# A change to a kernel

A Trainium2 kernel in Tile. Each change is traced through the code before it is run; then its result is given, and at the end why.

## The inputs

From the reference program:

~~~python
kernel_name = 'mk_seq_preln_d1_jaxref_r4_9ed6d1'
_drawn_inputs = setup_inputs
def setup_inputs(seed: int=0):
    np.random.seed(seed)
    _w = jnp.asarray
    def _L0_attn_setup():
        import jax, jax.numpy as jnp
        import numpy as np
        DIM = 256
        HEADS = 16
        DIM_HEAD = 64
        DIM_INNER = HEADS * DIM_HEAD
        def rms_norm(x, gamma):
            eps = 1e-12
            norm = jnp.maximum(jnp.linalg.norm(x, axis=-1, keepdims=True), eps)
            return x / norm * x.shape[-1] ** 0.5 * (gamma + 1.0)
        key = jax.random.key(seed)
        k1, k2, k3 = jax.random.split(key, 3)
        x = jax.random.normal(k1, (2, 512, DIM), dtype=jnp.float32)
        gamma = jnp.zeros((DIM,), dtype=jnp.float32)
        w_qkv = jax.random.normal(k2, (DIM, DIM_INNER * 3), dtype=jnp.float32) * DIM ** (-0.5)
        w_out = jax.random.normal(k3, (DIM_INNER, DIM), dtype=jnp.float32) * DIM_INNER ** (-0.5)
        return {'x': x, 'gamma': gamma, 'w_qkv': w_qkv, 'w_out': w_out}
    _L0_attn_in = _L0_attn_setup()
    def _L0_ffn_setup():
        import jax, jax.numpy as jnp
        import numpy as np
        NUM_EXPERTS = 8
        TOP_K = 2
        key = jax.random.key(seed)
        ks = jax.random.split(key, 4)
        B, S, H, F = (4, 1024, 256, 1024)
        x = jax.random.normal(ks[0], (B, S, H), dtype=jnp.float32)
        router_w = jax.random.normal(ks[1], (H, NUM_EXPERTS), dtype=jnp.float32) * 0.02
        w1 = jax.random.normal(ks[2], (H, F), dtype=jnp.float32) * 0.02
        b1 = jnp.zeros((F,), dtype=jnp.float32)
        w2 = jax.random.normal(ks[3], (F, H), dtype=jnp.float32) * 0.02
        b2 = jnp.zeros((H,), dtype=jnp.float32)
        return {'x': x, 'router_w': router_w, 'w1': w1, 'b1': b1, 'w2': w2, 'b2': b2}
    _L0_ffn_in = _L0_ffn_setup()
    _d = {'L0_attn_x': _L0_attn_in['x'], 'L0_attn_gamma': _L0_attn_in['gamma'], 'L0_attn_w_qkv': _L0_attn_in['w_qkv'], 'L0_attn_w_out': _L0_attn_in['w_out'], 'L0_ffn_router_w': _L0_ffn_in['router_w'], 'L0_ffn_w1': _L0_ffn_in['w1'], 'L0_ffn_b1': _L0_ffn_in['b1'], 'L0_ffn_w2': _L0_ffn_in['w2'], 'L0_ffn_b2': _L0_ffn_in['b2']}
    _x0 = _d['L0_attn_x']
    _d['L0_attn_x'] = jax.random.normal(jax.random.fold_in(jax.random.key(seed), 1), (8, 512, 256), dtype=_x0.dtype)
    del _x0
    return _d
def setup_inputs(seed=0):
    import zlib
    import numpy as np
    out = dict(_drawn_inputs(seed))
    spreads = {'L0_attn_gamma': (0.0, 0.416), 'L0_ffn_b1': (0.0, 0.1), 'L0_ffn_b2': (0.0, 0.1)}
    factors = {'L0_ffn_router_w': 8.0}
    for name, (base, spread) in spreads.items():
        noise = np.random.default_rng([zlib.crc32(name.encode()), seed]).standard_normal(out[name].shape)
        drawn = base * np.exp(spread * noise) if base else spread * noise
        out[name] = jnp.asarray(drawn.astype(out[name].dtype))
    for name, factor in factors.items():
        out[name] = (out[name] * factor).astype(out[name].dtype)
    return out
~~~

## The kernel

This version passes the check below. Parts that the changes do not touch are left out, as marked.

~~~python
from contextlib import ExitStack
from math import log
import concourse.bass as bass
import concourse.tile as tile
from concourse import mybir
from concourse.bass import ts
from concourse.masks import make_identity
from concourse._compat import with_exitstack
F32 = mybir.dt.float32
F32R = mybir.dt.float32r
F16 = mybir.dt.float16
U32 = mybir.dt.uint32
AF = mybir.ActivationFunctionType
ALU = mybir.AluOpType
AX = mybir.AxisListType
PSUM = bass.MemoryType.PSUM
DRAM = bass.MemoryType.DRAM
HEADS = 16
DH = 64
LN_EPS = 1e-5
NORM_EPS = 1e-12
P = 128
KEEP = False
PIN = 127
FREE = 1
RING = 4
SHIFT = 10
VW = 130
class Ordered:
    def __init__(self, tc, engine, on=False):
        self.tc, self.engine, self.on, self.last = tc, engine, on, None
    def __getattr__(self, name):
        method = getattr(self.engine, name)
        def issue(*args, **kw):
            i = method(*args, **kw)
            if self.on:
                if self.last is not None:
                    self.tc.add_manual_dep(
                        i.ins, self.last.name,
                        mybir.DependencyInfo(
                            mybir.DependencyClass.NoSync, mybir.DependencyReason.DATA
# ... lines 42 to 48 left out
    def __init__(self, tc):
        nc = tc.nc
        self.tensor = Ordered(tc, nc.tensor, True)
        self.vector, self.scalar = Ordered(tc, nc.vector), Ordered(tc, nc.scalar)
        self.gpsimd, self.sync = Ordered(tc, nc.gpsimd), Ordered(tc, nc.sync)
    def keep_order(self, on):
        for e in (self.vector, self.scalar, self.gpsimd, self.sync):
            e.on = on
# ... lines 57 to 70 left out
):
    nc = Core(tc)
    nc.keep_order(True)
    B, S, D = x.shape
    INNER = HEADS * DH
    NE = router_w.shape[1]
    NF = w1.shape[1] // P
    NT = S // P
    NC = D // P
    NP = HEADS // 2
    NTA = B * NT
    const = ctx.enter_context(tc.tile_pool(name="const", bufs=1))
    stat = ctx.enter_context(tc.tile_pool(name="stat", bufs=1))
    tiny = ctx.enter_context(tc.tile_pool(name="tiny", bufs=3))
    stage = ctx.enter_context(tc.tile_pool(name="stage", bufs=6))
    dram = ctx.enter_context(tc.tile_pool(name="dram", bufs=1, space=DRAM))
# ... lines 87 to 89 left out
    def load_x(b, queues=(nc.sync,)):
        xs[b] = const.tile([P, NT, D], F32, tag="x", name=f"x{b}", bufs=2)
        for i, q in enumerate(queues):
            rows = ts(i, NT // len(queues))
            q.dma_start(out=xs[b][:, rows, :], in_=xr[b][:, rows, :])
    def staged(name, src, eng, shape=(NC, 512)):
        t = stage.tile([P, *shape], F32, tag="stage", name=name)
        eng.dma_start(out=t, in_=src)
        return t
    wqkv_r = w_qkv.rearrange("(c p) f -> p c f", p=P)
    load_x(0, (nc.sync, nc.scalar))
    gam = const.tile([P, NC], F32, name="gam")
    nc.sync.dma_start(out=gam, in_=gamma.rearrange("(c p) -> p c", p=P))
    raw = {}
    for name, off, eng in (
        ("q0", 0, nc.scalar), ("k0", INNER, nc.sync), ("v0", 2 * INNER, nc.sync),
        ("v1", 2 * INNER + 512, nc.sync), ("q1", 512, nc.sync), ("k1", INNER + 512, nc.sync),
    ):
        raw[name] = staged(f"w_{name}", wqkv_r[:, :, off : off + 512], eng)
    load_x(1)
    w_r = const.tile([P, NC, NE], F32, name="w_r")
    nc.sync.dma_start(out=w_r, in_=router_w.rearrange("(c p) e -> p c e", p=P))
    b_1 = const.tile([P, NF], F32, name="b_1")
    nc.sync.dma_start(out=b_1, in_=b1.rearrange("(c p) -> p c", p=P))
    b_2 = const.tile([P, D], F32, name="b_2")
    nc.sync.dma_start(out=b_2, in_=b2.partition_broadcast(P))
    ident = const.tile([P, P], F32, name="ident")
    make_identity(tc.nc, ident)
    halves = const.tile([P, 2, NT], F32, name="halves")
    nc.vector.memset(halves[:, 0, :], -0.5)
    nc.vector.memset(halves[:, 1, :], 0.5)
    ones = const.tile([P, P], F32R, name="ones")
    nc.vector.memset(ones.bitcast(F32), 1.0)
    gam1 = const.tile([P, NC], F32, name="gam1")
    first = const.tile([P, 1], F32, name="first")
    nc.scalar.activation(first, ones[:, 0:1].bitcast(F32), AF.Exp)
    wqk = [const.tile([P, NC, HEADS, P], F32R, tag=f"big{i}", name=f"wqk{i}") for i in range(2)]
    wr = const.tile([P, NC, 2 * NE], F32R, name="wr")
    def split(hi, lo, src, eng):
        nc.scalar.copy(hi, src)
        eng.tensor_tensor(lo, src, hi.bitcast(F32), ALU.subtract)
    def part_qk(n, half, c):
        hs, cs = slice(half * 8, half * 8 + 8), ts("qk".index(n), DH)
        src = raw[f"{n}{half}"].rearrange("p c (h e) -> p c h e", e=DH)[:, c]
        return wqk[0][:, c, hs, cs], wqk[1][:, c, hs, cs], src
    x2d = [dram.tile([P, NT, D], F32, tag=f"x2_{b}", name=f"x2_{b}") for b in range(B)]
    yTd = [dram.tile([P, NC, 2, S], F32, tag=f"yT_{b}", name=f"yT_{b}") for b in range(B)]
    comb = stat.tile([P, B, NT], F32, name="comb")
    with ExitStack() as att:
        work = att.enter_context(tc.tile_pool(name="work", bufs=1))
        e_p = att.enter_context(tc.tile_pool(name="e", bufs=4))
        hl_p = att.enter_context(tc.tile_pool(name="hl", bufs=2))
        o_p = att.enter_context(tc.tile_pool(name="o", bufs=2))
        ps_a = att.enter_context(tc.tile_pool(name="ps_a", bufs=2, space=PSUM))
        ps_s = att.enter_context(tc.tile_pool(name="ps_s", bufs=2, space=PSUM))
        ps_o = att.enter_context(tc.tile_pool(name="ps_o", bufs=1, space=PSUM))
        ps_m = att.enter_context(tc.tile_pool(name="ps_m", bufs=3, space=PSUM))
        def ring(name):
            return [work.tile([P, S], F32R, tag=f"{name}{r}", name=f"{name}{r}") for r in range(RING)]
        KK, QQ, K1, QL = ring("KK"), ring("QQ"), ring("K1"), ring("QL")
        VT = [work.tile([P, HEADS, VW], F16, tag=f"VT{r}", name=f"VT{r}") for r in range(2 * NT)]
        wv = [work.tile([P, NC, INNER], F32R, tag=f"wv{i}", name=f"wv{i}") for i in range(2)]
        wo = [work.tile([P, NP, D], F32R, tag=f"wo{i}", name=f"wo{i}") for i in range(2)]
        MX = [work.tile([P, 32], F32, tag=f"MX{r}", name=f"MX{r}") for r in range(3)]
        xnT, O, OT, po, hl = {}, {}, {}, {}, {}
        def bank(name):
            return ps_m.tile([P, S], F32, tag="pm", name=name)
        scales, wsq = {}, {}
        def square_wv(c, j):
            if j not in wsq:
                wsq[j] = stage.tile([P, NC, 512], F32R, tag="stage", name=f"wsq{j}")
            nc.scalar.activation(
                wsq[j][:, c, :], raw[f"v{j}"][:, c, :], AF.Square, scale=gam1[:, c : c + 1]
            )
        def sum_wv():
            pn = bank("pn")
            for j in range(NP):
                for c in range(NC):
                    nc.tensor.matmul(
                        pn[:, 2 * j : 2 * j + 2], wsq[j // 4][:, c, ts(j % 4, P)], ones[:, 0:2],
                        start=(c == 0 and j == 0), stop=(c == NC - 1), skip_group_check=True,
                    )
            return pn[:, 0 : 2 * NP].rearrange("p (j two) -> p j two", two=2)[:, :, 0]
        def find_scales(pn):
            v = nc.vector
            n2 = stat.tile([P, NP], F32, name="n2")
            v.tensor_scalar(n2, pn, 1e-30, 1e36, ALU.max, ALU.min)
            u = stat.tile([P, NP], U32, name="u")
            v.tensor_scalar(u, n2.bitcast(U32), 23, None, ALU.logical_shift_right)
            v.tensor_scalar(u, u, 3, None, ALU.add)
            v.tensor_scalar(u, u, 1, None, ALU.logical_shift_right)
            s = stat.tile([P, NP], U32, name="s")
            v.tensor_scalar(s, u, -1, 202, ALU.mult, ALU.add)
            si = stat.tile([P, NP], U32, name="si")
            v.tensor_scalar(si, u, 52, None, ALU.add)
            v.tensor_scalar(s, s, 23, None, ALU.logical_shift_left)
            v.tensor_scalar(si, si, 23, None, ALU.logical_shift_left)
            scales["v"], scales["o"] = s.bitcast(F32), si.bitcast(F32)
        def spread_scales(j, eng):
            dg = stage.tile([P, 4, P], F32R, tag="stage", name=f"dg{j}")
            ps = bank(f"ps{j}")
            for i in range(4):
                k = 4 * j + i
                eng.tensor_scalar(dg[:, i, :], ident, scales["v"][:, k : k + 1], None, ALU.mult)
            for i in range(4):
                nc.tensor.matmul(ps[:, ts(i, P)], ones, dg[:, i, :], start=True, stop=True)
            return ps
        def scale_wv(c, j, ps):
            rv = raw[f"v{j}"][:, c, :]
            nc.vector.tensor_tensor(rv, rv, ps, ALU.mult)
        def split_wv(c, j, eng):
            cols = ts(j, 512)
            split(wv[0][:, c, cols], wv[1][:, c, cols], raw[f"v{j}"][:, c, :], eng)
        raw_o = {}
        def load_wo(j):
            wo_r = w_out.rearrange("(c p) d -> p c d", p=P)
            raw_o[j] = staged(f"w_o{j}", wo_r[:, ts(j, 4), :], nc.sync, (4, D))
        def split_wo(k):
            t = raw_o[k // 4][:, k % 4, :]
            nc.vector.tensor_scalar(t, t, scales["o"][:, k : k + 1], None, ALU.mult)
            split(wo[0][:, k, :], wo[1][:, k, :], t, nc.vector)
        def split_wr():
            hi, lo = wr[:, :, 0:NE], wr[:, :, NE : 2 * NE]
            split(hi, lo, w_r, nc.vector)
        norm1, norm2 = {}, {}
        def new_norm(norm, b, tag):
            norm[b] = [tiny.tile([P, NT], F32, tag=f"{n}{tag}", name=n) for n in ("nm", "ssq")]
        def square(nm, ssq, xt, t):
            sq = e_p.tile([P, D], F32, tag="e", name="sq")
            c = slice(t, t + 1)
            nc.scalar.activation(sq, xt[:, t, :], AF.Square, bias=nm[:, c], accum_out=ssq[:, c])
        def sums1(b, ts_):
            if b not in norm1:
                new_norm(norm1, b, 1)
            nm = norm1[b][0][:, ts_]
            nc.vector.tensor_reduce(nm, xs[b][:, ts_, :], AX.X, ALU.add)
            nc.vector.tensor_scalar_mul(nm, nm, -1.0 / D)
        def scale1(b):
            ssq = norm1[b][1]
            t = tiny.tile([P, 2, NT], F32, tag="pow1", name="pow1")
            nc.vector.tensor_scalar(t[:, 0, :], ssq, 1.0 / D, LN_EPS, ALU.mult, ALU.add)
            nc.vector.tensor_scalar_max(t[:, 1, :], ssq, 1e-30)
            nc.gpsimd.tensor_tensor(t, t, halves, ALU.pow)
            norm1[b] += [t[:, 1, :], t[:, 0, :]]
        def scale1_length(b):
            norm, rstd = norm1[b][2:]
            nc.vector.tensor_mul(norm, norm, rstd)
        def scale1_floor(b):
            nc.vector.tensor_scalar_max(norm1[b][2], norm1[b][2], NORM_EPS)
        def scale1_invert(b):
            nc.vector.reciprocal(norm1[b][2], norm1[b][2])
        def scale1_product(b):
            norm, rstd = norm1[b][2:]
            nc.vector.scalar_tensor_tensor(norm, rstd, float(D) ** 0.5, norm, ALU.mult, ALU.mult)
        SCALE1 = (scale1, scale1_length, scale1_floor, scale1_invert, scale1_product)
        xn = {}
        def normalize(norm, b, t, tag):
            if t == 0:
                xn[tag, b] = work.tile([P, NT, D], F32, tag="xn", name=f"{tag}{b}")
            nm, _, sc = norm[b][:3]
            c = slice(t, t + 1)
            nc.vector.tensor_scalar(
                xn[tag, b][:, t, :], xs[b][:, t, :], nm[:, c], sc[:, c], ALU.add, ALU.mult
            )
        def transpose_x(b, c):
            if c == 0:
                xnT[b] = work.tile([P, NC, 2, S], F32R, tag="xnT", name=f"xnT{b}")
            pt = bank("pt")
            for t in range(NT):
                nc.tensor.transpose(pt[:, ts(t, P)], xn["x", b][:, t, ts(c, P)], ident)
            g = gam1[:, c : c + 1]
            hi, lo = xnT[b][:, c, 0, :], xnT[b][:, c, 1, :]
            return (
                lambda: nc.scalar.activation(hi, pt, AF.Copy, scale=g),
                lambda: nc.vector.scalar_tensor_tensor(
                    lo, pt, g, hi.bitcast(F32), ALU.mult, ALU.subtract
                ),
            )
        PARTS = ((0, 0), (1, 0), (0, 1))
        def make_v(b, t, j):
            pm = bank("pv")
            k = 0
            for c in range(NC):
                for i, m in PARTS:
                    nc.tensor.matmul(
                        pm, xnT[b][:, c, i, ts(t, P)], wv[m][:, c, ts(j, 512)],
                        start=(k == 0), stop=(k == 3 * NC - 1),
                    )
                    k += 1
            vt = VT[(b % 2) * NT + t][:, 8 * j : 8 * j + 8, :]
            src = pm.rearrange("p (h e) -> p h e", e=DH)
            return (
                lambda: nc.scalar.copy(vt[:, :, 0:DH], src),
                lambda: nc.vector.tensor_tensor(
                    vt[:, :, DH + 2 : VW], src, vt[:, :, 0:DH], ALU.subtract
                ),
            )
        def qkv(g):
            b, h = divmod(g, HEADS)
            pm = bank("pqk")
            k = 0
            for c in range(NC):
                for i, m in PARTS:
                    nc.tensor.matmul(
                        pm, wqk[m][:, c, h, :], xnT[b][:, c, i, :],
                        start=(k == 0), stop=(k == 3 * NC - 1),
                    )
                    k += 1
            r = g % RING
            kk, qq, k1, ql = KK[r], QQ[r], K1[r], QL[r]
            def copy(dst, src):
                nc.sync.dma_start(out=dst.bitcast(F32), in_=src.bitcast(F32))
            def high():
                nc.scalar.copy(kk, pm)
                copy(qq[0:DH, :], kk[0:DH, :])
                copy(k1[0:DH, :], kk[DH:P, :])
                copy(qq[DH:P, :], kk[0:DH, :])
            def low():
                nc.vector.tensor_tensor(ql, pm, kk.bitcast(F32), ALU.subtract)
                copy(kk[0:DH, :], ql[DH:P, :])
            return high, low
        def find_max(g, t):
            r = g % RING
            pa = ps_a.tile([P, S], F32, tag="pa", name="pa")
            nc.tensor.matmul(pa, QQ[r][0:DH, ts(t, P)], K1[r][0:DH, :], start=True, stop=True)
            mx = MX[g % len(MX)]
            return lambda: nc.vector.tensor_reduce(
                mx[:, t : t + 1], pa, AX.X, ALU.max, negate=True
            )
        def place_max(g):
            mt = tiny.tile([32, P], F32, tag="mt", name=f"mt{g}")
            for i in range(4):
                nc.vector.transpose(mt[:, ts(i, 32)], MX[g % len(MX)][ts(i, 32), :])
            nc.vector.tensor_scalar_add(mt[0:NT, :], mt[0:NT, :], SHIFT * log(2.0) * DH**0.5)
            dst = QL[g % RING][DH : DH + 1, :].bitcast(F32)
            nc.sync.dma_start(out=dst.rearrange("o (t q) -> o t q", t=NT), in_=mt[0:NT, :])
        def scores(g, c):
            r = g % RING
            ps = ps_s.tile([P, S], F32, tag="ps", name="ps")
# ... lines 329 to 332 left out
            if c == 0:
                hl[g] = [
                    hl_p.tile([P, NT, S], F16, tag=f"e{i}", name=f"e{i}_{g}") for i in range(2)
                ]
            hi, lo = hl[g][0][:, c, :], hl[g][1][:, c, :]
            e = e_p.tile([P, S], F32, tag="e", name="e")
            def exp():
                nc.scalar.activation(e, ps, AF.Exp, scale=DH**-0.5)
                nc.scalar.activation(hi, ps, AF.Exp, scale=DH**-0.5)
            return exp, lambda eng: eng.tensor_tensor(lo, e, hi, ALU.subtract)
        def weigh(g, c):
            b, h = divmod(g, HEADS)
            if c == 0:
                po[g] = ps_o.tile([P, NT, P], F32, tag="po", name=f"po{g}")
# ... lines 347 to 357 left out
        def divide(g):
            h = g % HEADS
            hl.pop(g)
            rden = tiny.tile([P, NT, 1], F32, tag="rden", name="rden")
            nc.vector.reciprocal(rden, po[g][:, :, DH : DH + 1])
            if h % 2 == 0:
                O[g // 2] = o_p.tile([P, NT, P], F32, tag="O", name=f"O{g // 2}")
            nc.vector.tensor_tensor(
                O[g // 2][:, :, ts(h % 2, DH)], po.pop(g)[:, :, 0:DH],
                rden.to_broadcast([P, NT, DH]), ALU.mult,
            )
        def transpose_o(p):
            pt = bank("pot")
            for t in range(NT):
                nc.tensor.transpose(pt[:, ts(t, P)], O[p][:, t, :], ident)
            O.pop(p)
            OT[p] = stage.tile([P, 2, S], F32R, tag="stage", name=f"OT{p}")
            hi, lo = OT[p][:, 0, :], OT[p][:, 1, :]
            return (
                lambda: nc.scalar.copy(hi, pt),
                lambda: nc.vector.tensor_tensor(lo, pt, hi.bitcast(F32), ALU.subtract),
            )
        def project(b, half, t):
            pm = bank("pp")
            k = 0
# ... lines 383 to 396 left out
            def add():
                nc.vector.scalar_tensor_tensor(
                    xt, pm[:, :D], 1.0, xt, ALU.mult, ALU.add, accum_out=nm
                )
                nc.sync.dma_start(out=x2d[b][:, t, :], in_=xt)
                nc.vector.tensor_scalar_mul(nm, nm, -1.0 / D)
            return None, add
        def square1(b, t):
            square(*norm1[b][:2], xs[b], t)
        def square2(b, t):
            square(*norm2[b][:2], xs[b], t)
        def scale2(b):
            t = tiny.tile([P, NT], F32, tag="pow2", name="pow2")
            nc.vector.tensor_scalar(t, norm2[b][1], 1.0 / D, LN_EPS, ALU.mult, ALU.add)
            nc.gpsimd.tensor_tensor(t, t, halves[:, 0, :], ALU.pow)
            norm2[b].append(t)
        yTs, lgT = {}, {}
        def transpose_y(b, c):
# ... lines 415 to 417 left out
            yT = stage.tile([P, 2, S], F32R, tag="stage", name=f"yT{b}_{c}")
            yTs[b, c] = yT
            hi, lo = yT[:, 0, :], yT[:, 1, :]
            def high():
                nc.scalar.copy(hi, py)
                nc.sync.dma_start(out=yTd[b][:, c, 0], in_=hi.bitcast(F32))
            def low():
                nc.vector.tensor_tensor(lo, py, hi.bitcast(F32), ALU.subtract)
                nc.sync.dma_start(out=yTd[b][:, c, 1], in_=lo.bitcast(F32))
            return high, low
        def router_logits(b):
# ... lines 429 to 439 left out
            lgT[b] = e_p.tile([2 * NE, S], F32, tag="e", name="lgT")
            return lambda: nc.scalar.copy(lgT[b], pl[0 : 2 * NE, :]), None
        def transpose_logits(b):
            pr = bank("pr")
            for t in range(NT):
                nc.tensor.transpose(
                    pr[:, ts(t, 2 * NE)], lgT[b][:, ts(t, P)], ident[0 : 2 * NE, 0 : 2 * NE]
                )
            lg = tiny.tile([P, NT, 2 * NE], F32, tag="lg", name="lg")
            lgs[b] = lg
            return None, lambda: nc.vector.tensor_copy(lg, pr[:, 0 : NT * 2 * NE])
        lgs = {}
        def route(b):
            prob = tiny.tile([P, NT, NE], F32, tag="prob", name="prob")
            one = tiny.tile([P, NT, 1], F32, tag="one", name="one")
            best = tiny.tile([P, NT, 8], F32, tag="best", name="best")
            tops, v = best[:, :, 0:2], nc.vector
            ones8 = one.to_broadcast([P, NT, NE])
            def best_of(t):
                v.max(best[:, t, :], prob[:, t, :])
            return [
                lambda: v.tensor_tensor(
                    prob, lgs[b][:, :, 0:NE], lgs[b][:, :, NE : 2 * NE], ALU.add
                ),
                lambda: v.tensor_reduce(one, prob, AX.X, ALU.max),
                lambda: v.tensor_tensor(prob, prob, ones8, ALU.subtract),
                lambda: nc.scalar.activation(prob, prob, AF.Exp),
                lambda: v.tensor_reduce(one, prob, AX.X, ALU.add),
                lambda: v.reciprocal(one, one),
                lambda: v.tensor_tensor(prob, prob, ones8, ALU.mult),
                lambda: [best_of(t) for t in range(NT)],
                lambda: v.tensor_reduce(one, tops, AX.X, ALU.add),
                lambda: v.reciprocal(one, one),
                lambda: v.tensor_tensor(tops, tops, one.to_broadcast([P, NT, 2]), ALU.mult),
                lambda: v.tensor_reduce(comb[:, b, :], tops, AX.X, ALU.add),
            ]
        def both(fn, *args):
            for part in fn(*args):
                if part is not None:
                    part()
        for r in range(len(MX)):
            nc.gpsimd.memset(MX[r], 0.0)
        for r in range(RING):
            nc.gpsimd.memset(K1[r][DH : DH + 1, :].bitcast(F32), 1.0)
        for r in range(2 * NT):
            nc.gpsimd.memset(VT[r][:, :, DH : DH + 2], 1.0)
        for t in range(NT):
            sums1(0, slice(t, t + 1))
            square(*norm1[0], xs[0], t)
        nc.vector.tensor_scalar_add(gam1, gam, 1.0)
        scale1(0)
        for c in range(NC):
            split(*part_qk("q", 0, c), nc.vector)
        for c in range(NC):
            split(*part_qk("k", 0, c), nc.gpsimd)
        for fn in SCALE1[1:]:
            fn(0)
        for t in range(NT):
            normalize(norm1, 0, t, "x")
        for c in range(NC):
            square_wv(c, 0)
        for c in range(NC):
            both(transpose_x, 0, c)
        for c in range(NC):
            square_wv(c, 1)
        both(qkv, 0)
        pn = sum_wv()
        both(qkv, 1)
        find_scales(pn)
        for j in range(2):
            ps = spread_scales(j, nc.vector)
            for c in range(NC):
                scale_wv(c, j, ps)
            for c in range(NC):
                split_wv(c, j, (nc.vector, nc.gpsimd)[c])
        units = {}
        def at(slot, pos, fn, *args):
            units.setdefault((slot, pos), []).append((fn, args))
        bits = ([], [])
        def bit(row, slot, fn, *args):
            bits[row].append((slot, fn, args))
        def take(s, n=1):
            for row in bits:
                for _ in range(n):
                    if row and row[0][0] <= s:
                        _, fn, args = row.pop(0)
                        fn(*args)
        routes = {}
        def route_step(b, k):
            if k == 0:
                routes[b] = route(b)
            routes[b][k]()
        NH = B * HEADS
        for b in range(B):
            s0 = b * HEADS
            for p in range(NP - (b == B - 1)):
                at(s0 + 2 * p + 3, "a", transpose_o, b * NP + p)
            when = ((10, "a"), (10, "b"), (11, "b"), (12, "a"))
            if b == B - 1:
                when = ((12, "b"), (13, "b"), (14, "a"), (14, "b"))
            for t, (slot, pos) in enumerate(when):
                at(s0 + slot, pos, project, b, 0, t)
            for i in range(2 * NT):
                if b == 0:
                    at(-2 + i // 4, "b", make_v, b, i // 2, i % 2)
                else:
                    at(s0 - 3 + (i + 1) // 2, "ba"[i % 2], make_v, b, i // 2, i % 2)
            if b + 1 < B:
                for t, (slot, pos) in enumerate(((18, "a"), (18, "b"), (19, "b"), (20, "a"))):
                    at(s0 + slot, pos, project, b, 1, t)
                    bit(1, s0 + slot + (0.5 if pos == "a" else 1), square2, b, t)
                bit(1, s0 + 20.5, scale2, b)
                for t in range(NT):
                    bit(1, s0 + 20.5, normalize, norm2, b, t, "y")
                if b + 2 < B:
                    bit(1, s0 + 21, load_x, b + 2)
                for c in range(NC):
                    at(s0 + 23 + c, "ba"[c], transpose_y, b, c)
                at(s0 + 24, "b", router_logits, b)
                at(s0 + 26, "a", transpose_logits, b)
                for k in range(12):
                    bit(1, s0 + 26.5, route_step, b, k)
                for t in range(NT):
                    bit(0, s0 + 7, sums1, b + 1, slice(t, t + 1))
                    bit(0, s0 + 7, square1, b + 1, t)
                for fn in SCALE1:
                    bit(0, s0 + 7, fn, b + 1)
                for t in range(NT):
                    bit(0, s0 + 7, normalize, norm1, b + 1, t, "x")
                for c in range(NC):
                    at(s0 + 12, "ab"[c], transpose_x, b + 1, c)
        def run(slot, pos):
            later = []
            for fn, args in units.pop((slot, pos), []):
                parts = fn(*args)
                if slot < 0:
                    finish([parts])
                elif parts:
                    later.append(parts)
            return later
        def finish(later):
            for parts in later:
                for part in parts:
                    if part is not None:
                        part()
        yT, x2, hs, res, ffn_w, ffn_raw = {}, {}, {}, {}, {}, {}
        def load_w(n, j):
            if n not in ffn_w:
                shape = [P, 2, NC, NF * P] if n == 1 else [P, 2, NF, D]
                ffn_w[n] = const.tile(shape, F32R, tag=f"big{n - 1}", name=f"w{n}s")
            if n == 1:
                if j == 0:
                    ffn_raw[n] = work.tile([P, 2, NC, 512], F32, tag="xnT", name="w_1")
                t = ffn_raw[n][:, j]
                src = w1.rearrange("(c p) f -> p c f", p=P)[:, :, ts(j, 512)]
            else:
                pool, tag = ((const, "x"), (work, "xn"))[j]
                bufs = {"bufs": 2} if j == 0 else {}
                t = pool.tile([P, NT, D], F32, tag=tag, name=f"w_2{j}", **bufs)
                src = w2.rearrange("(c p) d -> p c d", p=P)[:, ts(j, 4), :]
            nc.sync.dma_start(out=t, in_=src)
            ffn_raw[n, j] = t
        def split_w(n, j, i, eng):
            w, t = ffn_w[n], ffn_raw[n, j]
            if n == 1:
                split(w[:, 0, i, ts(j, 512)], w[:, 1, i, ts(j, 512)], t[:, i, :], eng)
            else:
                r, q = slice(4 * j + 2 * i, 4 * j + 2 * i + 2), slice(2 * i, 2 * i + 2)
                split(w[:, 0, r, :], w[:, 1, r, :], t[:, q, :], eng)
        def load_y(b):
            yT[b] = []
            if b % 2:
                both_c = work.tile([P, NC, 2, S], F32R, tag="xnT", name=f"y_{b}")
            for c in range(NC):
                if b % 2:
                    t = both_c[:, c]
                else:
                    t = stage.tile([P, 2, S], F32R, tag="stage", name=f"y_{b}_{c}")
                nc.sync.dma_start(out=t.bitcast(F32), in_=yTd[b][:, c])
                yT[b].append(t)
        def load_x2(b):
            x2[b] = hl_p.tile([P, NT, D], F32, tag="e0", name=f"x2s_{b}")
            nc.sync.dma_start(out=x2[b], in_=x2d[b])
        def expand(b, f):
            if f < NT:
                t = work.tile([P, 2, S], F32R, tag=f"VT{b % 2 * NT + f}", name=f"h{b}_{f}")
                hs[b, f] = t[:, 0, :], t[:, 1, :]
            else:
                hs[b, f] = tuple(
                    work.tile([P, S], F32R, tag=f"{n}{f - NT}", name=f"{n}{b}_{f}")
                    for n in (("KK", "QQ"), ("K1", "QL"))[b % 2]
                )
            if f % 2 == 0:
                ph = ps_s.tile([P, S], F32, tag="ps", name="ph")
            else:
                ph = ps_a.tile([P, S], F32, tag="pa", name="ph")
# ... lines 636 to 643 left out
            h = e_p.tile([P, S], F32, tag="e", name="h")
            hi, lo = hs[b, f]
            def gelu():
                for dst in (h, hi):
                    nc.scalar.activation(dst, ph, AF.Gelu_apprx_tanh, bias=b_1[:, f : f + 1])
            return gelu, lambda: nc.vector.tensor_tensor(lo, h, hi.bitcast(F32), ALU.subtract)
        def contract(b, t):
            if t == 0:
                res[b] = hl_p.tile([P, NT, D], F32, tag="e1", name=f"res{b}")
# ... lines 653 to 661 left out
            r = res[b][:, t, :]
            nc.vector.tensor_tensor(r, pf[:, :D], b_2, ALU.add)
            nc.vector.scalar_tensor_tensor(
                r, r, comb[:, b, t : t + 1], x2[b][:, t, :], ALU.mult, ALU.add
            )
            nc.sync.dma_start(out=outr[b][:, t, :], in_=r)
        for j in range(2):
            at(NH - 4, "d", load_w, 1, j)
            at(NH - 4, "d", load_w, 2, j)
        for n in (1, 2):
            for j in range(2):
                for i in range(2):
                    if n == 1:
                        bit(1, NH - 2 + j * 0.5, split_w, n, j, i, nc.vector)
        at(NH - 1, "d", load_y, 0)
        for c in range(NC):
            bit(0, 0, split, *part_qk("q", 1, c), nc.vector)
            bit(0, 0, split, *part_qk("k", 1, c), nc.gpsimd)
        bit(0, 0, split_wr)
        for j in range(2):
            bit(0, 1, load_wo, j)
        for k in range(NP):
            bit(0, 2, split_wo, k)
        for row in bits:
            row.sort(key=lambda item: item[0])
        before, max3 = [], None
        for s in range(-2, NH + 1):
            if s == FREE:
                nc.keep_order(KEEP)
            if s == PIN:
                nc.keep_order(True)
            live = 0 <= s < NH
            ahead = 0 <= s + 2 < NH
            if live:
                exp0, low0 = scores(s, 0)
                exp1, low1 = scores(s, 1)
            if max3:
                max3()
                place_max(s + 1)
            finish(before)
            if live:
                exp0()
            if ahead:
                max0 = find_max(s + 2, 0)
            more = 1 < s + 3 < NH
            if more:
                high_qk, low_qk = qkv(s + 3)
# ... lines 709 to 732 left out
            if ahead:
                max2 = find_max(s + 2, 2)
            if 0 <= s - 1 < NH:
                for c in range(NT):
                    weigh(s - 1, c)
            if live:
                exp3()
                low3(nc.vector if s == NH - 1 else nc.gpsimd)
            if ahead:
                max2()
            take(s + 0.5)
            take(s + 0.5)
            run(s, "d")
            before = run(s, "b")
            if 0 <= s - 1 < NH:
                divide(s - 1)
            max3 = find_max(s + 2, 3) if ahead else None
            take(s + 0.7)
        finish(before)
        take(NH + 9, 99)
        b = B - 1
        tail = []
        for t in range(NT):
            tail += [(split_w, 2, t // 2, t % 2, nc.vector), (both, project, b, 1, t)]
        tail += [(square2, b, t) for t in range(NT)] + [(scale2, b), None, None]
        tail += [(normalize, norm2, b, t, "y") for t in range(NT)] + [None, None]
        for c in range(NC):
            tail += [(both, transpose_y, b, c), None]
        tail += [(both, router_logits, b), None, None, (both, transpose_logits, b), None]
        tail += [(route_step, b, k) for k in range(12)]
        nc.scalar.activation(first, ones[:, 0:1].bitcast(F32), AF.Gelu_apprx_tanh)
        first_rows = expand(0, 0)
        both(transpose_o, NH // 2 - 1)
        finish([first_rows])
        def step(fn, *args):
            fn(*args)
            if tail:
                item = tail.pop(0)
                if item is not None:
                    item[0](*item[1:])
        for bb in range(B + 1):
# ... lines 774 to 784 left out
_INS = [
# ... lines 786 to 788 left out
_OUTS = [((8, 512, 256), "float32")]
def kernel(**inputs):
# ... lines 791 to 796 left out
    arrays, args = {}, []
    for name in _INS:
        a = _np.ascontiguousarray(inputs[name])
        arrays[f"in_{name}_dram"] = a
        args.append(
            nc.dram_tensor(
# ... lines 803 to 805 left out
    for i, (shape, dtype) in enumerate(_OUTS):
        dt = _mybir.dt.from_np(_np.dtype(dtype))
        args.append(nc.dram_tensor(f"out_{i}_dram", shape, dt, kind="ExternalOutput").ap())
# ... lines 809 to 814 left out
~~~

## The check

Each version is built for the chip and then run in the instruction-level simulator with its race detector on. The run must end, and the outputs must be finite and agree with the reference within bounds. A version can fail by a data race, a semaphore race, a deadlock, NaN or inf, wrong values, a read of memory that it has not written, or a refusal by the build. The simulator fills memory that was never written with NaN and refuses most reads of bytes that still belong to an earlier tile. Tile gives a tile its slot at its first write; tiles of one tag take their slots in the order in which the code first writes them, while other ready work may be reordered; a deadlock over slots is found when the kernel is built. The race detector takes semaphore waits and drains, with what follows from them, as order. Queue order serves between TensorE's matmuls and transposes, except in the row-tile case below; on another engine it does not order a compute instruction's write after an earlier compute instruction's read, whatever the distance. It also counts as data races, when nothing orders them, two engines on one PSUM bank and 32-partition quadrant, reads included; two matmuls from different row tiles of one tiling mode into one bank and quadrant; and two Pool instructions in which different Q7 cores both read or both write the same 16 partitions, the cores being counted from each operand's start partition. A wait on an engine's compute instruction covers its earlier compute instructions. Most reads of SBUF or PSUM bytes last written under another tensor's name are refused, padding included.

## Change 1, to the kernel above

~~~diff
--- before.py
+++ after.py
@@ -22,7 +22,9 @@
 P = 128
 KEEP = False
 PIN = 127
-FREE = 1
+FREE = 3
+V1 = 3
+WARM = 40
 RING = 4
 SHIFT = 10
 VW = 130
@@ -106,13 +108,13 @@
         ("v1", 2 * INNER + 512, nc.sync), ("q1", 512, nc.sync), ("k1", INNER + 512, nc.sync),
     ):
         raw[name] = staged(f"w_{name}", wqkv_r[:, :, off : off + 512], eng)
-    load_x(1)
     w_r = const.tile([P, NC, NE], F32, name="w_r")
-    nc.sync.dma_start(out=w_r, in_=router_w.rearrange("(c p) e -> p c e", p=P))
     b_1 = const.tile([P, NF], F32, name="b_1")
-    nc.sync.dma_start(out=b_1, in_=b1.rearrange("(c p) -> p c", p=P))
     b_2 = const.tile([P, D], F32, name="b_2")
-    nc.sync.dma_start(out=b_2, in_=b2.partition_broadcast(P))
+    def load_small():
+        nc.sync.dma_start(out=w_r, in_=router_w.rearrange("(c p) e -> p c e", p=P))
+        nc.sync.dma_start(out=b_1, in_=b1.rearrange("(c p) -> p c", p=P))
+        nc.sync.dma_start(out=b_2, in_=b2.partition_broadcast(P))
     ident = const.tile([P, P], F32, name="ident")
     make_identity(tc.nc, ident)
     halves = const.tile([P, 2, NT], F32, name="halves")
@@ -122,12 +124,14 @@
     nc.vector.memset(ones.bitcast(F32), 1.0)
     gam1 = const.tile([P, NC], F32, name="gam1")
     first = const.tile([P, 1], F32, name="first")
+    cold = const.tile([P, 256], F16, name="cold")
+    nc.gpsimd.memset(cold, 0.0)
     nc.scalar.activation(first, ones[:, 0:1].bitcast(F32), AF.Exp)
     wqk = [const.tile([P, NC, HEADS, P], F32R, tag=f"big{i}", name=f"wqk{i}") for i in range(2)]
     wr = const.tile([P, NC, 2 * NE], F32R, name="wr")
     def split(hi, lo, src, eng):
         nc.scalar.copy(hi, src)
-        eng.tensor_tensor(lo, src, hi.bitcast(F32), ALU.subtract)
+        return lambda: eng.tensor_tensor(lo, src, hi.bitcast(F32), ALU.subtract)
     def part_qk(n, half, c):
         hs, cs = slice(half * 8, half * 8 + 8), ts("qk".index(n), DH)
         src = raw[f"{n}{half}"].rearrange("p c (h e) -> p c h e", e=DH)[:, c]
@@ -161,56 +165,59 @@
             nc.scalar.activation(
                 wsq[j][:, c, :], raw[f"v{j}"][:, c, :], AF.Square, scale=gam1[:, c : c + 1]
             )
-        def sum_wv():
-            pn = bank("pn")
-            for j in range(NP):
+        def sum_wv(j):
+            pn = bank(f"pn{j}")
+            for i in range(4):
                 for c in range(NC):
                     nc.tensor.matmul(
-                        pn[:, 2 * j : 2 * j + 2], wsq[j // 4][:, c, ts(j % 4, P)], ones[:, 0:2],
-                        start=(c == 0 and j == 0), stop=(c == NC - 1), skip_group_check=True,
+                        pn[:, 2 * i : 2 * i + 2], wsq[j][:, c, ts(i, P)], ones[:, 0:2],
+                        start=(c == 0 and i == 0), stop=(c == NC - 1), skip_group_check=True,
                     )
-            return pn[:, 0 : 2 * NP].rearrange("p (j two) -> p j two", two=2)[:, :, 0]
-        def find_scales(pn):
+            return None, lambda: find_scales(j, pn[:, 0:8].rearrange("p (i two) -> p i two", two=2))
+        def find_scales(j, pn):
             v = nc.vector
-            n2 = stat.tile([P, NP], F32, name="n2")
-            v.tensor_scalar(n2, pn, 1e-30, 1e36, ALU.max, ALU.min)
-            u = stat.tile([P, NP], U32, name="u")
+            n2 = stat.tile([P, 4], F32, name=f"n2_{j}")
+            v.tensor_scalar(n2, pn[:, :, 0], 1e-30, 1e36, ALU.max, ALU.min)
+            u = stat.tile([P, 4], U32, name=f"u_{j}")
             v.tensor_scalar(u, n2.bitcast(U32), 23, None, ALU.logical_shift_right)
             v.tensor_scalar(u, u, 3, None, ALU.add)
             v.tensor_scalar(u, u, 1, None, ALU.logical_shift_right)
-            s = stat.tile([P, NP], U32, name="s")
+            s = stat.tile([P, 4], U32, name=f"s_{j}")
             v.tensor_scalar(s, u, -1, 202, ALU.mult, ALU.add)
-            si = stat.tile([P, NP], U32, name="si")
+            si = stat.tile([P, 4], U32, name=f"si_{j}")
             v.tensor_scalar(si, u, 52, None, ALU.add)
             v.tensor_scalar(s, s, 23, None, ALU.logical_shift_left)
             v.tensor_scalar(si, si, 23, None, ALU.logical_shift_left)
-            scales["v"], scales["o"] = s.bitcast(F32), si.bitcast(F32)
-        def spread_scales(j, eng):
-            dg = stage.tile([P, 4, P], F32R, tag="stage", name=f"dg{j}")
+            scales[j] = s.bitcast(F32), si.bitcast(F32)
+        diag = {}
+        def place_scales(j):
+            diag[j] = stage.tile([P, 4, P], F32R, tag="stage", name=f"dg{j}")
+            for i in range(4):
+                nc.scalar.activation(
+                    diag[j][:, i, :], ident, AF.Copy, scale=scales[j][0][:, i : i + 1]
+                )
+        def spread_scales(j):
             ps = bank(f"ps{j}")
             for i in range(4):
-                k = 4 * j + i
-                eng.tensor_scalar(dg[:, i, :], ident, scales["v"][:, k : k + 1], None, ALU.mult)
-            for i in range(4):
-                nc.tensor.matmul(ps[:, ts(i, P)], ones, dg[:, i, :], start=True, stop=True)
-            return ps
+                nc.tensor.matmul(ps[:, ts(i, P)], ones, diag[j][:, i, :], start=True, stop=True)
+            return None, lambda: [scale_wv(c, j, ps) for c in range(NC)]
         def scale_wv(c, j, ps):
             rv = raw[f"v{j}"][:, c, :]
             nc.vector.tensor_tensor(rv, rv, ps, ALU.mult)
         def split_wv(c, j, eng):
             cols = ts(j, 512)
-            split(wv[0][:, c, cols], wv[1][:, c, cols], raw[f"v{j}"][:, c, :], eng)
+            return split(wv[0][:, c, cols], wv[1][:, c, cols], raw[f"v{j}"][:, c, :], eng)
         raw_o = {}
         def load_wo(j):
             wo_r = w_out.rearrange("(c p) d -> p c d", p=P)
             raw_o[j] = staged(f"w_o{j}", wo_r[:, ts(j, 4), :], nc.sync, (4, D))
         def split_wo(k):
             t = raw_o[k // 4][:, k % 4, :]
-            nc.vector.tensor_scalar(t, t, scales["o"][:, k : k + 1], None, ALU.mult)
-            split(wo[0][:, k, :], wo[1][:, k, :], t, nc.vector)
+            nc.vector.tensor_scalar(t, t, scales[k // 4][1][:, k % 4 : k % 4 + 1], None, ALU.mult)
+            return split(wo[0][:, k, :], wo[1][:, k, :], t, nc.vector)
         def split_wr():
             hi, lo = wr[:, :, 0:NE], wr[:, :, NE : 2 * NE]
-            split(hi, lo, w_r, nc.vector)
+            return split(hi, lo, w_r, nc.vector)
         norm1, norm2 = {}, {}
         def new_norm(norm, b, tag):
             norm[b] = [tiny.tile([P, NT], F32, tag=f"{n}{tag}", name=n) for n in ("nm", "ssq")]
@@ -477,6 +484,9 @@
             for part in fn(*args):
                 if part is not None:
                     part()
+        warm = bank("warm")
+        for i in range(WARM):
+            nc.tensor.matmul(warm[:, 0:256], cold[:, 0:P], cold, start=True, stop=True)
         for r in range(len(MX)):
             nc.gpsimd.memset(MX[r], 0.0)
         for r in range(RING):
@@ -488,42 +498,83 @@
             square(*norm1[0], xs[0], t)
         nc.vector.tensor_scalar_add(gam1, gam, 1.0)
         scale1(0)
-        for c in range(NC):
-            split(*part_qk("q", 0, c), nc.vector)
-        for c in range(NC):
-            split(*part_qk("k", 0, c), nc.gpsimd)
+        lows = [split(*part_qk("q", 0, c), nc.vector) for c in range(NC)]
+        lows += [split(*part_qk("k", 0, c), nc.gpsimd) for c in range(NC)]
+        for low in lows:
+            low()
         for fn in SCALE1[1:]:
             fn(0)
         for t in range(NT):
             normalize(norm1, 0, t, "x")
         for c in range(NC):
             square_wv(c, 0)
-        for c in range(NC):
-            both(transpose_x, 0, c)
+        parts = [transpose_x(0, c) for c in range(NC)]
+        _, scales0 = sum_wv(0)
+        high0, low0 = qkv(0)
+        for high, _ in parts:
+            high()
+        for _, low in parts:
+            low()
+        scales0()
+        high1, low1 = qkv(1)
+        high0()
+        place_scales(0)
+        low0()
+        _, scale0 = spread_scales(0)
+        high1()
+        high2, low2 = qkv(2)
+        low1()
+        scale0()
+        lows = [split_wv(c, 0, (nc.vector, nc.gpsimd)[c]) for c in range(NC)]
+        for low in lows:
+            low()
+        maxes = [find_max(0, t) for t in range(2)]
+        v0 = make_v(0, 0, 0)
+        high2()
+        maxes[0]()
+        maxes[1]()
+        maxes = [find_max(0, t) for t in range(2, NT)]
+        v1 = make_v(0, 1, 0)
+        v0[0]()
+        maxes[0]()
+        maxes[1]()
+        place_max(0)
+        low2()
+        v0[1]()
+        max0 = find_max(1, 0)
+        v2 = make_v(0, 2, 0)
+        v1[0]()
+        max0()
+        v1[1]()
+        max1 = find_max(1, 1)
+        v3 = make_v(0, 3, 0)
+        v2[0]()
+        max1()
+        v2[1]()
+        max2 = find_max(1, 2)
+        max2()
+        max3 = find_max(1, 3)
         for c in range(NC):
             square_wv(c, 1)
-        both(qkv, 0)
-        pn = sum_wv()
-        both(qkv, 1)
-        find_scales(pn)
-        for j in range(2):
-            ps = spread_scales(j, nc.vector)
-            for c in range(NC):
-                scale_wv(c, j, ps)
-            for c in range(NC):
-                split_wv(c, j, (nc.vector, nc.gpsimd)[c])
         units = {}
         def at(slot, pos, fn, *args):
             units.setdefault((slot, pos), []).append((fn, args))
         bits = ([], [])
         def bit(row, slot, fn, *args):
             bits[row].append((slot, fn, args))
+        held = []
         def take(s, n=1):
+            last = held[:]
+            held.clear()
             for row in bits:
                 for _ in range(n):
                     if row and row[0][0] <= s:
                         _, fn, args = row.pop(0)
-                        fn(*args)
+                        rest = fn(*args)
+                        if rest:
+                            held.append(rest)
+            for rest in last:
+                rest()
         routes = {}
         def route_step(b, k):
             if k == 0:
@@ -540,9 +591,9 @@
             for t, (slot, pos) in enumerate(when):
                 at(s0 + slot, pos, project, b, 0, t)
             for i in range(2 * NT):
-                if b == 0:
-                    at(-2 + i // 4, "b", make_v, b, i // 2, i % 2)
-                else:
+                if b == 0 and i % 2:
+                    at(V1 + i // 2, "b", make_v, b, i // 2, 1)
+                elif b > 0:
                     at(s0 - 3 + (i + 1) // 2, "ba"[i % 2], make_v, b, i // 2, i % 2)
             if b + 1 < B:
                 for t, (slot, pos) in enumerate(((18, "a"), (18, "b"), (19, "b"), (20, "a"))):
@@ -572,9 +623,7 @@
             later = []
             for fn, args in units.pop((slot, pos), []):
                 parts = fn(*args)
-                if slot < 0:
-                    finish([parts])
-                elif parts:
+                if parts:
                     later.append(parts)
             return later
         def finish(later):
@@ -602,10 +651,12 @@
         def split_w(n, j, i, eng):
             w, t = ffn_w[n], ffn_raw[n, j]
             if n == 1:
-                split(w[:, 0, i, ts(j, 512)], w[:, 1, i, ts(j, 512)], t[:, i, :], eng)
+                return split(w[:, 0, i, ts(j, 512)], w[:, 1, i, ts(j, 512)], t[:, i, :], eng)
             else:
                 r, q = slice(4 * j + 2 * i, 4 * j + 2 * i + 2), slice(2 * i, 2 * i + 2)
-                split(w[:, 0, r, :], w[:, 1, r, :], t[:, q, :], eng)
+                return split(w[:, 0, r, :], w[:, 1, r, :], t[:, q, :], eng)
+        def both_w(*args):
+            split_w(*args)()
         def load_y(b):
             yT[b] = []
             if b % 2:
@@ -677,15 +728,22 @@
         for c in range(NC):
             bit(0, 0, split, *part_qk("q", 1, c), nc.vector)
             bit(0, 0, split, *part_qk("k", 1, c), nc.gpsimd)
-        bit(0, 0, split_wr)
+        bit(0, 3, split_wr)
+        at(0, "b", sum_wv, 1)
+        bit(1, 1.1, place_scales, 1)
+        at(1, "b", spread_scales, 1)
+        for c in range(NC):
+            bit(1, 2.1, split_wv, c, 1, (nc.vector, nc.gpsimd)[c])
+        at(2, "d", load_x, 1)
         for j in range(2):
-            bit(0, 1, load_wo, j)
+            at(2, "d", load_wo, j)
+        at(3, "d", load_small)
         for k in range(NP):
-            bit(0, 2, split_wo, k)
+            bit(0, 4, split_wo, k)
         for row in bits:
             row.sort(key=lambda item: item[0])
-        before, max3 = [], None
-        for s in range(-2, NH + 1):
+        before = [v3]
+        for s in range(NH + 1):
             if s == FREE:
                 nc.keep_order(KEEP)
             if s == PIN:
@@ -750,10 +808,11 @@
             take(s + 0.7)
         finish(before)
         take(NH + 9, 99)
+        take(NH + 9)
         b = B - 1
         tail = []
         for t in range(NT):
-            tail += [(split_w, 2, t // 2, t % 2, nc.vector), (both, project, b, 1, t)]
+            tail += [(both_w, 2, t // 2, t % 2, nc.vector), (both, project, b, 1, t)]
         tail += [(square2, b, t) for t in range(NT)] + [(scale2, b), None, None]
         tail += [(normalize, norm2, b, t, "y") for t in range(NT)] + [None, None]
         for c in range(NC):
~~~

### Trace

1. The hunks in order:
   - Constants: `FREE` goes from 1 to 3; `V1` and `WARM` are new.
   - `load_x(1)` leaves the preamble, and the DMAs of `w_r`, `b_1`, `b_2` move into `load_small`.
   - `cold` is a new F16 const tile of 512 bytes per partition.
   - `split` now returns its subtract as a lambda.
   - `sum_wv(j)` and `find_scales(j)` work on halves. `place_scales` puts `dg{j}` (tag stage) on ScalarE, and `spread_scales` returns its multiply.
   - 40 warm matmuls write a bank of tag "pm".
   - The prologue is rewritten: transposes, `sum_wv(0)`, `qkv(0..2)`, maxes and `make_v(0, t, 0)`.
   - `take` gains `held`.
   - `make_v(0, t, 1)` moves to slots 3 to 6.
   - `run` loses its negative-slot case.
   - `split_w` returns its low part, and `both_w` calls it at once.
   - New bits and units appear at slots 0 to 4, and the loop starts at 0 with `before = [v3]`.
   - A last `take(NH + 9)` is added.

2. Warm matmuls. `cold` is filled by `nc.gpsimd.memset(cold, 0.0)` before them. K is 128, the output is 256 columns in one bank, and start and stop are both set. F16 operands are legal for TensorE, and nothing reads `warm`. The bank becomes free after matmul 39.

3. Halved scales. `sum_wv(0)` writes columns 0 to 7 of one bank, with start only on the first matmul. The Trainium skill's PSUM page says such a start clears the bits of the whole bank and that later matmuls overwrite where a bit is clear. Columns 2i and 2i+1 get c=0 as an overwrite and c=1 as an add. The view `pn[:, :, 0]` is [P, 4], which matches `n2`. The index `scales[k // 4][1][:, k % 4]` covers k from 0 to 7. The arithmetic is unchanged.

4. `place_scales` uses `AF.Copy` with a [P, 1] scale, the same form as `high` in `transpose_x`. Output is F32R in SBUF and `ident` is F32 in SBUF, so the operands are legal for ScalarE.

5. Stage ring, 6 slots. `w_q0, w_k0, w_v0, w_v1, w_q1, w_k1` fill it. `wsq0` needs a slot freed by the q0 splits, whose lows are called before it. `dg0` can use the slot of k0, also split by then. `wsq1` comes after the v0 splits, so `wsq0`, `dg0` and v0 have had all their readers traced. This ring asks for nothing from a later reader.

6. Prologue, traced in code order with `keep_order(True)` in force. `parts = [transpose_x(0, c) for c in range(NC)]` issues only the transposes into two banks named `pt`. The tile `xnT[0]` is created there, but its writes sit in the returned lambdas (`nc.scalar.activation(hi, pt, ...)` and the subtract into `lo`). Then `sum_wv(0)` issues matmuls into `pn0` and returns its reader as a lambda. Then comes `high0, low0 = qkv(0)`.

7. Question: does `qkv(0)` issue matmuls at the call? Its body runs `nc.tensor.matmul(pm, wqk[m][:, c, h, :], xnT[b][:, c, i, :], ...)` directly, six times, for c in 0, 1 and PARTS (0,0), (1,0), (0,1). All four pieces of `xnT[0]` are read. The loop `for high, _ in parts: high()` comes only afterwards. In the old code `both(transpose_x, 0, c)` ran both writes before `both(qkv, 0)`. The operand therefore has no earlier writer in program order. Access history makes the later `high` and `low` writes wait for these reads, not the other way round.

8. Question: what does the scheduler meet at that point? `ps_m` has `bufs=3` and all these banks share tag "pm". First-write order is `warm`, `pt` (c=0), `pt` (c=1), `pn0`, `pqk` (g=0).

   | tile | slot | free when |
   |---|---|---|
   | warm | 0 | after warm matmul 39 |
   | pt, c=0 | 1 | after its high and low |
   | pt, c=1 | 2 | after its high and low |
   | pn0 | 0 again | after `find_scales(0)` reads it |
   | pqk, g=0 | needs 1, 2 or 0 | see below |

9. Following each release. Slots 1 and 2 need `high` and `low`, which write `xnT[0]` after the `qkv(0)` matmuls that read those bytes. Slot 0 needs `scales0()`, a VectorE instruction traced after both lows, and `Ordered` on VectorE is on, so it stands behind them. The first `qkv(0)` matmul needs a slot, every slot needs a release, and every release stands behind `qkv(0)`. That is a closed cycle which no reordering opens. A fourth bank, were one free beside the eight that the pools take, would remove the cycle but leave a read of an unwritten tile.

10. The rest of the prologue, briefly. `make_v(0, 0, 0)` follows both `split_wv(c, 0)` lows. `find_max(0, t)` follows `high0()`, and `find_max(1, t)` follows `high1()`. `place_max(0)` writes row 64 of `QL[0]` after `low0()`. `place_max(1)` is reached at s=0 after `max3()`.

11. Main loop slots for half 1. `sum_wv(1)` in (0, "b") is finished at s=1, before a take no later than `take(1.5)` runs `place_scales(1)`, and `run(1, "b")` follows that. `scale_wv` is finished at s=2. The two `split_wv(c, 1)` go out by the second `take(2.5)`, with the last low by `take(2.7)`. `make_v(0, 0, 1)` runs at slot 3 and head 8 is weighed at s=9, so these hold.

12. `load_small` sits at (3, "d"), and `run(s, "d")` comes after both `take(s + 0.5)` calls. Row 0 holds four splits at 0, used up by s=1, then `split_wr` at 3. At s=3 a take no later than the first `take(3.5)` pops it, and `nc.scalar.copy(hi, src)` reads `w_r` before its DMA is traced. This is a second use before the first write, this time with no bank cycle around it. Hidden takes could only make it earlier.

13. `load_x(1)` at (2, "d") precedes `sums1(1, ...)` at slot 7. `load_wo` at (2, "d") precedes `split_wo` at 4. `b_1` and `b_2` have their visible uses only in the tail. `take(NH + 9)` flushes `held`.

14. Weighing. Two places read a tile that no earlier instruction writes: `xnT[0]` in `qkv(0)` and `w_r` in `split_wr`. Either would surface as an unwritten read if the build got through. At the first one, the three "pm" slots also form a cycle on every schedule, and a cycle over slots is found when the kernel is built, before any simulation. The forecast is a deadlock, with an unwritten read as the runner-up should the builder treat the reader without a writer differently.

Verdict before the run: it deadlocks (chance of passing: 2 in 100).

### Result

The version deadlocked.

~~~text
DeadlockException: Deadlock detected!
Tile pqk_298 (needed by I-299, InstMatmult from kernel.py::37) is waiting for a slot of tag 'pm' of pool 'ps_m' (bufs=3); all of that tag's slots are held by pn0_289, pt_279, pt_284.
If the tiles on a line above must be live at the same time, raise bufs= for their tag or give some of them another tag.
  line 868, in kernel: with _tile.TileContext(nc, schedule_with_timeline_sim=True) as tc:
~~~

## Trying a fix

Steps 6 to 9 found it: I-299 is the first `qkv(0)` matmul, `pqk_298` its bank. `pt_279` and `pt_284` wait for the later high and low parts, and `pn0_289` for `scales0()` behind them. Step 12's premature `w_r` read is mended too.

~~~diff
--- before.py
+++ after.py
@@ -511,9 +511,9 @@
         parts = [transpose_x(0, c) for c in range(NC)]
         _, scales0 = sum_wv(0)
-        high0, low0 = qkv(0)
         for high, _ in parts:
             high()
         for _, low in parts:
             low()
+        high0, low0 = qkv(0)
         scales0()
         high1, low1 = qkv(1)
@@ -729,5 +729,5 @@
             bit(0, 0, split, *part_qk("q", 1, c), nc.vector)
             bit(0, 0, split, *part_qk("k", 1, c), nc.gpsimd)
-        bit(0, 3, split_wr)
+        bit(0, 4, split_wr)
         at(0, "b", sum_wv, 1)
         bit(1, 1.1, place_scales, 1)
~~~

`qkv(0)` now follows all four writes of `xnT[0]`, and both `pt` banks have had their readers. Later prologue calls hold at most three "pm" banks. `split_wr` waits for slot 4, after `load_small` at (3, "d"); three visible takes a slot still empty the nine items before slot 7. The remaining risks are the left-out takes, the space for `cold`, and a race or another slot cycle that the deadlock hid. Chance of passing: 82 in 100.

The patched version passed the check.

The run confirms that the patched version builds and passes, though it was not run on a chip. The patch cures the slot cycle. It gives up only the early issue of `qkv(0)`, which the operand never allowed, and one slot of earliness for `split_wr`, which also puts each `split_wo` one take later. Moving `load_small` to (2, "d") would also put the `w_r` load before its reader. The second hunk was not tested alone.

## Why change 1 failed

The deciding rule is that dependencies follow the order in which the code issues accesses, and that a tile wants its slot at its first write, in code order within a tag. It comes from the stated behaviour of Tile together with the code. Before the change, `both(transpose_x, 0, c)` called both parts at once, so each `pt` bank was read and each half of `xnT[0]` written before `both(qkv, 0)`.

On a chip. The build stops while the instructions are being ordered, so no program exists and nothing reaches a chip.

The trace in hindsight. The forecast of a deadlock was right, and steps 6 to 9 decided it. Step 12's second fault stood in the printed code but was not reached, because the build stopped first. The patched version mends it with `bit(0, 4, split_wr)`, after `at(3, "d", load_small)`, and no run showed that fault by itself. The first result settles only the slot cycle. Step 14's alternative, an unwritten read at `xnT[0]`, was never reached.

To carry over. When a change splits a helper into a part issued at the call and lambdas run later, or moves apart the parts of a helper already split, as here, check that each lambda that writes a tile is called before the first helper that reads it, then list who releases each slot of a shared PSUM tag at that point.
